# A change to a kernel

A Trainium2 kernel in raw Bass. Each change is traced through the code before it is run; then its result is given, and at the end why.

## The inputs

From the reference program:

~~~python
kernel_name = 'mk_cond_resid_d2_seqx_r2_a05498'
_drawn_inputs = setup_inputs
def setup_inputs(seed: int=0):
    np.random.seed(seed)
    _w = jnp.asarray
    def _rec_inputs():
        import jax
        import jax.numpy as jnp
        _rk = jax.random.key(seed)
        x = -0.000125 + 0.9999 * jax.random.normal(jax.random.fold_in(_rk, 1), (32, 128, 512), jnp.float32)
        _lenS = 128 - jax.random.randint(jax.random.fold_in(_rk, 7), (32,), 0, max(1, 128 // 4) + 1, jnp.int32)
        _lenS2 = 128 - jax.random.randint(jax.random.fold_in(_rk, 8), (32,), 0, max(1, 128 // 4) + 1, jnp.int32)
        cond_1024 = -0.00493535 + 1.00056 * jax.random.normal(jax.random.fold_in(_rk, 11), (32, 512), jnp.float32)
        return (x, cond_1024)
    x, cond_1024 = _rec_inputs()
    def _L0_cond_setup():
        import jax, jax.numpy as jnp
        import numpy as np
        N, T, D, H = (64, 256, 512, 512)
        key = jax.random.key(seed)
        k1, k2, k3, k4 = jax.random.split(key, 4)
        x = jax.random.normal(k1, (N, T, D), dtype=jnp.float32)
        h0 = jax.random.normal(k2, (N, H), dtype=jnp.float32)
        Wx = jax.random.normal(k3, (D, H), dtype=jnp.float32) / np.sqrt(D)
        Wh = jax.random.normal(k4, (H, H), dtype=jnp.float32) / np.sqrt(H)
        b = jnp.zeros((H,), dtype=jnp.float32)
        return {'x': x, 'h0': h0, 'Wx': Wx, 'Wh': Wh, 'b': b}
    _L0_cond_all = _L0_cond_setup()
    _L0_cond_in = {k: v for k, v in _L0_cond_all.items() if k in ('Wx', 'Wh', 'b')}
    del _L0_cond_all
    def _L1_cond_setup():
        import jax, jax.numpy as jnp
        import numpy as np
        import math
        N, T, D, H = (64, 256, 512, 512)
        key = jax.random.key(seed)
        k1, k2, k3, k4 = jax.random.split(key, 4)
        x = jax.random.normal(k1, (N, T, D), dtype=jnp.float32)
        h0 = jax.random.normal(k2, (N, H), dtype=jnp.float32)
        Wx = jax.random.normal(k3, (D, 4 * H), dtype=jnp.float32) / math.sqrt(D)
        Wh = jax.random.normal(k4, (H, 4 * H), dtype=jnp.float32) / math.sqrt(H)
        b = jnp.zeros((4 * H,), dtype=jnp.float32)
        return {'x': x, 'h0': h0, 'Wx': Wx, 'Wh': Wh, 'b': b}
    _L1_cond_all = _L1_cond_setup()
    _L1_cond_in = {k: v for k, v in _L1_cond_all.items() if k in ('Wx', 'Wh', 'b')}
    del _L1_cond_all
    return {'x': x, 'cond_1024': cond_1024, 'L0_cond_Wx': _L0_cond_in['Wx'], 'L0_cond_Wh': _L0_cond_in['Wh'], 'L0_cond_b': _L0_cond_in['b'], 'L1_cond_Wx': _L1_cond_in['Wx'], 'L1_cond_Wh': _L1_cond_in['Wh'], 'L1_cond_b': _L1_cond_in['b']}
def setup_inputs(seed=0):
    import zlib
    import numpy as np
    out = dict(_drawn_inputs(seed))
    spreads = {'L0_cond_b': (0.0, 0.1), 'L1_cond_b': (0.0, 0.295)}
    factors = {}
    for name, (base, spread) in spreads.items():
        noise = np.random.default_rng([zlib.crc32(name.encode()), seed]).standard_normal(out[name].shape)
        drawn = base * np.exp(spread * noise) if base else spread * noise
        out[name] = jnp.asarray(drawn.astype(out[name].dtype))
    for name, factor in factors.items():
        out[name] = (out[name] * factor).astype(out[name].dtype)
    return out
~~~

## The kernel

This version passes the check below.

~~~python
from contextlib import ExitStack
import concourse.bass as bass
from concourse import mybir
ALU = mybir.AluOpType
ACT = mybir.ActivationFunctionType
F32 = mybir.dt.float32
F32R = mybir.dt.float32r
F16 = mybir.dt.float16
I32 = mybir.dt.int32
P = 128
TG = 4
STAGES = 5
DMA = 16
H_SCALE = 2.0 ** 14
def rnn_lstm_kernel(nc, x, h0, WxR, WhR, bR, WxL, WhL, bL, out):
    B, T, D = x.shape
    H = WhR.shape[0]
    J = H // P
    G = WhL.shape[1] // H
    GU = G * P
    NG = T // TG
    assert D == H and B * J == P and TG * B == P and J == TG and GU == 512
    ctx = ExitStack()
    with ctx:
        def sb(name, shape, dt=F32):
            return ctx.enter_context(nc.sbuf_tensor(name, shape, dt))
        def bank(name):
            return ctx.enter_context(nc.psum_tensor(name, [P, 512], F32))
        def sem(name):
            return ctx.enter_context(nc.semaphore(name))
        def flat(t):
            return t[:, :, :].rearrange("p a n -> p (a n)")
        wxl_hi = sb("wxl_hi", [P, J, G * H], F32R)
        wxl_lo = sb("wxl_lo", [P, J, G * H], F32R)
        whl = sb("whl", [P, J, G * H])
        wxr_hi = sb("wxr_hi", [P, J, H], F32R)
        wxr_lo = sb("wxr_lo", [P, J, H], F32R)
        whr = sb("whr", [P, J, H])
        bias_l = sb("bias_l", [P, J, G, P])
        bias_r = sb("bias_r", [P, H])
        ident = sb("ident", [P, P])
        x_rows = [sb("x_rows0", [P, D]), sb("x_rows1", [P, D])]
        xT_hi = sb("xT_hi", [P, J, P], F32R)
        xT_lo = sb("xT_lo", [P, J, P], F32R)
        xT = sb("xT", [P, J, TG, B])
        yT = sb("yT", [P, J, TG, B])
        yT_hi = sb("yT_hi", [P, J, P], F32R)
        yT_lo = sb("yT_lo", [P, J, P], F32R)
        xr_sliced = [sb("xr_sliced0", [P, TG, P]), sb("xr_sliced1", [P, TG, P])]
        xl_sliced = [sb("xl_sliced0", [P, TG, GU]), sb("xl_sliced1", [P, TG, GU])]
        x_sliced = sb("x_sliced", [P, TG, P])
        y_sliced = [sb("y_sliced0", [P, TG, P]), sb("y_sliced1", [P, TG, P])]
        result = sb("result", [P, TG, P])
        h0_sliced = sb("h0_sliced", [P, P])
        pre_r = sb("pre_r", [P, P])
        h_r = sb("h_r", [P, P])
        hT_r = sb("hT_r", [P, J, B])
        pre_l = sb("pre_l", [P, GU])
        gates = sb("gates", [P, GU])
        fc = sb("fc", [P, P])
        ig = sb("ig", [P, P])
        c = sb("c", [P, P])
        tanh_c = sb("tanh_c", [P, P])
        h_l = sb("h_l", [P, P])
        hT_hi = sb("hT_hi", [P, P], F16)
        hT_lo = sb("hT_lo", [P, P], F16)
        h0T = sb("h0T", [P, P])
        peaks = sb("peaks", [P, 8])
        peaks_all = sb("peaks_all", [P, 8])
        scales = sb("scales", [P, 16])
        peak, power, inverse, scale, unscale = (scales[:, 2 * i:2 * i + 2] for i in range(5))
        w_col, h0_col = slice(0, 1), slice(1, 2)
        stage = xl_sliced + [sb("stage2", [P, TG, GU]), sb("stage3", [P, TG, GU])]
        WXR_STAGE, WXL_STAGE = 0, [1, 2, 3, 0]
        HIGH_AT = {(1, 1): 0, (1, 2): 1, (2, 0): 2, (2, 1): 3}
        LOW_AT = {(1, 1): 0, (1, 2): 1}
        LOW_ON_POOL = {(2, 0): 2, (2, 1): 2, (2, 2): 3, (2, 3): 3}
        MAX_AT = {(2, 1): [0], (2, 2): [1], (2, 3): [2, 3]}
        WHL_ORDER = [3, 2, 1, 0]
        WHL_HIGH_AT = {(3, 0): [0, 1], (3, 1): [2], (3, 2): [3]}
        WHL_LOW_AT = {(3, 1): [0], (3, 2): [1], (3, 3): [2, 3]}
        whl_place = {3: flat(stage[3]), 2: flat(stage[2]), 1: whl[:, 3, :], 0: whl[:, 2, :]}
        def whl_part(k, part):
            return whl_place[k].bitcast(F16)[:, part * G * H:(part + 1) * G * H]
        ps_l = bank("ps_l")
        ps_r = bank("ps_r")
        ps_tr = bank("ps_tr")
        ps_tl = bank("ps_tl")
        ps_xt = bank("ps_xt")
        ps_xr = bank("ps_xr")
        ps_xl = [bank("ps_xl0"), bank("ps_xl1")]
        s_h0 = sem("h0_loaded")
        s_wxr = sem("wxr_loaded")
        s_whr = sem("whr_loaded")
        s_wxl = [sem(f"wxl_loaded{k}") for k in range(J)]
        s_whl = [sem(f"whl_loaded{k}") for k in range(J)]
        s_bias_r = sem("bias_r_loaded")
        s_bias_l = sem("bias_l_loaded")
        s_ident0 = sem("ident_zeroed")
        s_ident = sem("ident_ready")
        s_c0 = sem("c_zeroed")
        w_hi = sem("weights_high")
        w_split = sem("weights_split")
        w_split_pool = sem("weights_split_pool")
        x_rows_in = [sem("x_rows_in0"), sem("x_rows_in1")]
        x_sliced_in = sem("x_sliced_in")
        x_T = sem("x_transposed")
        xT_high = sem("xT_high")
        xT_split = sem("xT_split")
        xT_whole = sem("xT_whole")
        xr_mm = sem("xr_product")
        xr_out = sem("xr_evacuated")
        rnn_mm = sem("rnn_product")
        rnn_pre = sem("rnn_preactivation")
        rnn_h = sem("rnn_h")
        rnn_T = sem("rnn_h_transposed")
        rnn_hT = sem("rnn_hT")
        y_done = sem("y_step")
        yT_done = sem("yT_step")
        yT_high = sem("yT_high")
        yT_split = sem("yT_split")
        xl_mm = sem("xl_product")
        xl_out = sem("xl_evacuated")
        lstm_mm = sem("lstm_product")
        lstm_pre = sem("lstm_preactivation")
        lstm_act = sem("lstm_activation")
        lstm_fc = sem("lstm_products_of_c")
        lstm_c = sem("lstm_c")
        lstm_h = sem("lstm_h")
        lstm_T = sem("lstm_h_transposed")
        lstm_hT_hi = sem("lstm_hT_high")
        lstm_hT_lo = sem("lstm_hT_low")
        h0T_kept = sem("h0T_kept")
        peak_sem = sem("peaks_taken")
        peaks_sem = sem("peaks_of_all_partitions")
        scale_sem = sem("scale_steps")
        whl_high = sem("whl_high")
        whl_split = sem("whl_split")
        out_done = sem("out_step")
        stored = sem("out_stored")
        SCALE_READY = 9
        FIRST_FULL, LAST_FULL = STAGES, NG - 4
        def schedule(eng, step):
            for n in range(FIRST_FULL):
                step(n, n)
            assert (LAST_FULL + 1 - FIRST_FULL) % 2 == 0
            with eng.Fori(FIRST_FULL, LAST_FULL, 2) as n:
                step(n, FIRST_FULL)
                step(n + 1, FIRST_FULL + 1)
            for n in range(LAST_FULL + 1, NG + STAGES - 1):
                step(n, n)
        def works(at, stage_of):
            return 0 <= at - stage_of < NG
        def wait(eng, s, value):
            if not (isinstance(value, int) and value <= 0):
                eng.wait_ge(s, value)
        def sliced_dram(t, first):
            v = t.rearrange("b t (j u) -> j b t u", j=J)
            return [v[j, :, bass.ds(first, TG), :] for j in range(J)]
        block = ctx.enter_context(nc.Block())
        @block.sync
        def _(sp):
            def load_x_rows(group, parity):
                src = x[:, bass.ds(group * TG, TG), :].rearrange("b t d -> t b d")
                sp.dma_start(x_rows[parity][:, :], src).then_inc(x_rows_in[parity], DMA)
            def load_x_sliced(group):
                for j, src in enumerate(sliced_dram(x, group * TG)):
                    sp.dma_start(x_sliced[j * B:(j + 1) * B, :, :], src).then_inc(x_sliced_in, DMA)
            def load_wxl(k):
                sp.dma_start(flat(stage[WXL_STAGE[k]]), WxL[k * P:(k + 1) * P, :]).then_inc(s_wxl[k], DMA)
            def load_whl(k):
                sp.dma_start(whl[:, k, :], WhL[k * P:(k + 1) * P, :]).then_inc(s_whl[k], DMA)
            def store(group):
                sp.wait_ge(out_done, TG * (group + 1))
                for j, dst in enumerate(sliced_dram(out, group * TG)):
                    sp.dma_start(dst, result[j * B:(j + 1) * B, :, :]).then_inc(stored, DMA)
            load_x_rows(0, 0)
            for j in range(J):
                sp.dma_start(h0_sliced[j * B:(j + 1) * B, :], h0[:, j * P:(j + 1) * P]).then_inc(s_h0, DMA)
            sp.dma_start(stage[WXR_STAGE][:, :, :], WxR.rearrange("(k p) n -> p k n", p=P)).then_inc(s_wxr, DMA)
            load_x_rows(1, 1)
            sp.dma_start(bias_r[:, :], bass.AP(tensor=bR.tensor, offset=0, ap=[[0, P], [1, H]])).then_inc(s_bias_r, DMA)
            sp.dma_start(whr[:, :, :], WhR.rearrange("(k p) n -> p k n", p=P)).then_inc(s_whr, DMA)
            load_x_sliced(0)
            for k in range(J - 1):
                load_wxl(k)
            sp.wait_ge(w_split, 1)
            load_wxl(J - 1)
            def body(n, at):
                if works(at, 1) and at > 1:
                    sp.wait_ge(y_done, (n - 1) * TG)
                    load_x_sliced(n - 1)
                if works(at, 4):
                    store(n - 4)
                if works(at + 2, 0):
                    sp.wait_ge(x_T, J * (n + 1))
                    load_x_rows(n + 2, at % 2)
                if at == 0:
                    for k in range(J):
                        load_whl(k)
                if at == 1:
                    for j in range(J):
                        sp.dma_start(bias_l[:, j, :, :], bass.AP(tensor=bL.tensor, offset=j * P,
                                                                 ap=[[0, P], [H, G], [1, P]])).then_inc(s_bias_l, DMA)
            schedule(sp, body)
            sp.wait_ge(stored, DMA * J * NG)
        def per_step(step):
            def body(n, at):
                for t in range(TG):
                    step(n, at, t)
            return body
        @block.gpsimd
        def _(pool):
            nc.gpsimd.memset(ident[:, :], 0.0).then_inc(s_ident0, 1)
            pool.wait_ge(s_ident0, 1)
            nc.gpsimd.affine_select(out=ident[:, :], in_=ident[:, :], compare_op=ALU.not_equal, fill=1.0, base=0,
                                    pattern=[[-1, P]], channel_multiplier=1).then_inc(s_ident, 1)
            def step(n, at, t):
                if works(at, 4):
                    s = (n - 4) * TG + t
                    if t == 0:
                        wait(pool, stored, DMA * J * (n - 4))
                    pool.wait_ge(lstm_h, s + 1)
                    nc.gpsimd.tensor_tensor(result[:, t, :], y_sliced[at % 2][:, t, :], h_l[:, :], ALU.add).then_inc(out_done, 1)
                if works(at, 2):
                    s = (n - 2) * TG + t
                    if t == 0:
                        pool.wait_ge(x_sliced_in, DMA * J * (n - 1))
                    if works(at, 4):
                        pool.wait_ge(out_done, (n - 4) * TG + t + 1)
                    pool.wait_ge(rnn_h, s + 1)
                    nc.gpsimd.tensor_tensor(y_sliced[at % 2][:, t, :], x_sliced[:, t, :], h_r[:, :], ALU.add).then_inc(y_done, 1)
                    if t == 0:
                        pool.wait_ge(xT_whole, n - 1)
                        wait(pool, yT_split, n - 2)
                    pool.wait_ge(rnn_hT, s + 2)
                    nc.gpsimd.tensor_tensor(yT[:, :, t, :], xT[:, :, t, :], hT_r[:, :, :], ALU.add).then_inc(yT_done, 1)
                if (at, t) in LOW_ON_POOL:
                    k = LOW_ON_POOL[at, t]
                    pool.wait_ge(w_hi, k + 2)
                    for quarter in (0, 1) if (at, t - 1) not in LOW_ON_POOL or LOW_ON_POOL[at, t - 1] != k else (2, 3):
                        cols = slice(quarter * H, (quarter + 1) * H)
                        nc.gpsimd.tensor_tensor(wxl_lo[:, k, cols], flat(stage[WXL_STAGE[k]])[:, cols],
                                                wxl_hi[:, k, cols].bitcast(F32), ALU.subtract).then_inc(w_split_pool, 1)
                if at == 2 and t == TG - 1:
                    pool.wait_ge(peak_sem, J + 1)
                    nc.gpsimd.partition_all_reduce(peaks_all[:, 0:J + 1], peaks[:, 0:J + 1], P,
                                                   bass.bass_isa.ReduceOp.max).then_inc(peaks_sem, 1)
                if t == TG - 1:
                    if works(at, 1):
                        pool.wait_ge(xT_split, n)
                        if works(at, 2):
                            pool.wait_ge(yT_done, (n - 1) * TG)
                        nc.gpsimd.tensor_tensor(xT[:, :, :, :].rearrange("p k t b -> p (k t b)"),
                                                xT_hi[:, :, :].bitcast(F32).rearrange("p k m -> p (k m)"),
                                                xT_lo[:, :, :].bitcast(F32).rearrange("p k m -> p (k m)"),
                                                ALU.add).then_inc(xT_whole, 1)
            schedule(pool, per_step(step))
        @block.scalar
        def _(act):
            def split_high(loaded, src, dst):
                act.wait_ge(loaded, DMA)
                nc.scalar.activation(dst, src, ACT.Copy).then_inc(w_hi, 1)
            split_high(s_wxr, flat(stage[WXR_STAGE]), flat(wxr_hi))
            act.wait_ge(rnn_T, 1)
            nc.scalar.activation(hT_r[:, :, :].rearrange("p k b -> p (k b)"), ps_tr[:, 0:P], ACT.Copy).then_inc(rnn_hT, 1)
            def step(n, at, t):
                if works(at, 4):
                    s = (n - 4) * TG + t
                    act.wait_ge(lstm_pre, 2 * s + 1)
                    nc.scalar.activation(gates[:, 0:2 * P], pre_l[:, 0:2 * P], ACT.Sigmoid).then_inc(lstm_act, 1)
                    act.wait_ge(lstm_pre, 2 * s + 2)
                    nc.scalar.activation(gates[:, 3 * P:GU], pre_l[:, 3 * P:GU], ACT.Tanh).then_inc(lstm_act, 1)
                    nc.scalar.activation(gates[:, 2 * P:3 * P], pre_l[:, 2 * P:3 * P], ACT.Sigmoid).then_inc(lstm_act, 1)
                    act.wait_ge(lstm_c, s + 1)
                    nc.scalar.activation(tanh_c[:, :], c[:, :], ACT.Tanh).then_inc(lstm_act, 1)
                if works(at, 2):
                    s = (n - 2) * TG + t
                    act.wait_ge(rnn_pre, s + 1)
                    wait(act, y_done, s)
                    nc.scalar.activation(h_r[:, :], pre_r[:, :], ACT.Tanh).then_inc(rnn_h, 1)
                    act.wait_ge(rnn_T, s + 2)
                    wait(act, yT_done, s)
                    nc.scalar.activation(hT_r[:, :, :].rearrange("p k b -> p (k b)"), ps_tr[:, 0:P],
                                         ACT.Copy).then_inc(rnn_hT, 1)
                if (at, t) in HIGH_AT:
                    k = HIGH_AT[at, t]
                    split_high(s_wxl[k], flat(stage[WXL_STAGE[k]]), wxl_hi[:, k, :])
                for i in WHL_HIGH_AT.get((at, t), []):
                    act.wait_ge(scale_sem, SCALE_READY)
                    wait(act, whl_split, i - 1)
                    nc.scalar.activation(whl_part(WHL_ORDER[i], 0), whl[:, WHL_ORDER[i], :], ACT.Copy,
                                         scale=scale[:, w_col]).then_inc(whl_high, 1)
                if t == TG - 1:
                    if works(at, 2):
                        act.wait_ge(yT_done, (n - 1) * TG)
                        if works(at, 3):
                            act.wait_ge(xl_mm, (n - 2) * J)
                        nc.scalar.activation(yT_hi[:, :, :].rearrange("p k m -> p (k m)"),
                                             yT[:, :, :, :].rearrange("p k t b -> p (k t b)"), ACT.Copy).then_inc(yT_high, 1)
                    if works(at, 0):
                        act.wait_ge(x_T, (n + 1) * J)
                        if works(at, 1):
                            act.wait_ge(xT_whole, n)
                        nc.scalar.activation(xT_hi[:, :, :].rearrange("p k m -> p (k m)"), ps_xt[:, :],
                                             ACT.Copy).then_inc(xT_high, 1)
            schedule(act, per_step(step))
        @block.vector
        def _(dve):
            nc.vector.memset(c[:, :], 0.0).then_inc(s_c0, 1)
            def split_low(src, high, dst):
                return nc.vector.tensor_tensor(dst, src, high.bitcast(F32), ALU.subtract)
            dve.wait_ge(w_hi, 1)
            split_low(flat(stage[WXR_STAGE]), flat(wxr_hi), flat(wxr_lo)).then_inc(w_split, 1)
            dve.wait_ge(s_h0, DMA * J)
            nc.vector.tensor_reduce(peaks[:, J:J + 1], h0_sliced[:, :], mybir.AxisListType.X, ALU.max,
                                    apply_absolute_value=True).then_inc(peak_sem, 1)
            dve.wait_ge(rnn_hT, 1)
            nc.vector.tensor_copy(h0T[:, :], hT_r[:, :, :].rearrange("p k b -> p (k b)")).then_inc(h0T_kept, 1)
            def find_scales():
                count = [0]
                def then(ins):
                    count[0] += 1
                    ins.then_inc(scale_sem, 1)
                    dve.wait_ge(scale_sem, count[0])
                dve.wait_ge(peaks_sem, 1)
                then(nc.vector.tensor_reduce(peak[:, w_col], peaks_all[:, 0:J], mybir.AxisListType.X, ALU.max))
                then(nc.vector.tensor_scalar(peak[:, w_col], peak[:, w_col], 2.0 ** -100, None, ALU.max))
                then(nc.vector.tensor_scalar(peak[:, h0_col], peaks_all[:, J:J + 1], 1.0, None, ALU.max))
                then(nc.vector.tensor_scalar(power.bitcast(I32), peak.bitcast(I32), 0x7F800000, None, ALU.bitwise_and))
                then(nc.vector.tensor_scalar(inverse[:, w_col], power[:, w_col], 2.0 ** -14, None, ALU.mult))
                then(nc.vector.tensor_scalar(inverse[:, h0_col], power[:, h0_col], 2.0 / H_SCALE, None, ALU.mult))
                then(nc.vector.reciprocal(scale, inverse))
                then(nc.vector.tensor_scalar(unscale[:, w_col], inverse[:, w_col], 1.0 / H_SCALE, None, ALU.mult))
                then(nc.vector.tensor_tensor(unscale[:, h0_col], inverse[:, w_col], inverse[:, h0_col], ALU.mult))
                assert count[0] == SCALE_READY
            def split_hT(src, factor):
                nc.vector.tensor_scalar(hT_hi[:, :], src, factor, None, ALU.mult).then_inc(lstm_hT_hi, 1)
            def split_hT_rest(src, factor):
                nc.vector.scalar_tensor_tensor(out=hT_lo[:, :], in0=src, scalar=factor, in1=hT_hi[:, :],
                                               op0=ALU.mult, op1=ALU.subtract).then_inc(lstm_hT_lo, 1)
            def prepare(at, t):
                if (at, t) in LOW_AT:
                    k = LOW_AT[at, t]
                    dve.wait_ge(w_hi, k + 2)
                    split_low(flat(stage[WXL_STAGE[k]]), wxl_hi[:, k, :], wxl_lo[:, k, :]).then_inc(w_split, 1)
                for k in MAX_AT.get((at, t), []):
                    dve.wait_ge(s_whl[k], DMA)
                    nc.vector.tensor_reduce(peaks[:, k:k + 1], whl[:, k, :], mybir.AxisListType.X, ALU.max,
                                            apply_absolute_value=True).then_inc(peak_sem, 1)
                if at == 3 and t == 0:
                    find_scales()
                for i in WHL_LOW_AT.get((at, t), []):
                    dve.wait_ge(whl_high, i + 1)
                    nc.vector.scalar_tensor_tensor(
                        out=whl_part(WHL_ORDER[i], 1), in0=whl[:, WHL_ORDER[i], :], scalar=scale[:, w_col],
                        in1=whl_part(WHL_ORDER[i], 0), op0=ALU.mult, op1=ALU.subtract).then_inc(whl_split, 1)
            def step(n, at, t):
                if works(at, 4):
                    s = (n - 4) * TG + t
                    first = at == 4 and t == 0
                    if first:
                        dve.wait_ge(s_c0, 1)
                    if t == 0:
                        dve.wait_ge(xl_out, J * (n - 3))
                    dve.wait_ge(lstm_mm, s + 1)
                    for half in (0, 1):
                        cols = slice(half * 2 * P, (half + 1) * 2 * P)
                        nc.vector.scalar_tensor_tensor(
                            out=pre_l[:, cols], in0=ps_l[:, cols], scalar=unscale[:, h0_col if first else w_col],
                            in1=xl_sliced[at % 2][:, t, cols], op0=ALU.mult, op1=ALU.add).then_inc(lstm_pre, 1)
                    dve.wait_ge(lstm_act, 4 * s + 1)
                    nc.vector.tensor_tensor(fc[:, :], gates[:, P:2 * P], c[:, :], ALU.mult).then_inc(lstm_fc, 1)
                    dve.wait_ge(lstm_act, 4 * s + 2)
                    nc.vector.tensor_tensor(ig[:, :], gates[:, 0:P], gates[:, 3 * P:GU], ALU.mult).then_inc(lstm_fc, 1)
                    dve.wait_ge(lstm_fc, 2 * s + 2)
                    nc.vector.tensor_tensor(c[:, :], fc[:, :], ig[:, :], ALU.add).then_inc(lstm_c, 1)
                if works(at, 2):
                    s = (n - 2) * TG + t
                    if t == 0:
                        dve.wait_ge(xr_out, 2 * (n - 1))
                    dve.wait_ge(rnn_mm, s + 1)
                    nc.vector.tensor_tensor(pre_r[:, :], ps_r[:, 0:P], xr_sliced[at % 2][:, t, :], ALU.add).then_inc(rnn_pre, 1)
                if at > 1:
                    prepare(at, t)
                if works(at, 4):
                    s = (n - 4) * TG + t
                    dve.wait_ge(lstm_act, 4 * s + 4)
                    wait(dve, out_done, s)
                    nc.vector.tensor_tensor(h_l[:, :], gates[:, 2 * P:3 * P], tanh_c[:, :], ALU.mult).then_inc(lstm_h, 1)
                    dve.wait_ge(lstm_T, s + 1)
                    split_hT(ps_tl[:, 0:P], H_SCALE)
                    dve.wait_ge(lstm_hT_hi, s + 2)
                    split_hT_rest(ps_tl[:, 0:P], H_SCALE)
                if works(at, 3):
                    if at == 3 and t == 0:
                        dve.wait_ge(s_bias_l, DMA * J)
                    dve.wait_ge(xl_mm, (n - 3) * J + t + 1)
                    for q in range(TG):
                        rows = slice(q * B, (q + 1) * B)
                        done = nc.vector.tensor_tensor(
                            xl_sliced[(at - 3) % 2][t * B:(t + 1) * B, q, :], ps_xl[t % 2][rows, :],
                            bias_l[rows, t, :, :].rearrange("p g u -> p (g u)"), ALU.add)
                    done.then_inc(xl_out, 1)
                if works(at, 1) and t % 2 == 0:
                    if at == 1 and t == 0:
                        dve.wait_ge(s_bias_r, DMA)
                    dve.wait_ge(xr_mm, (n - 1) * 2 + t // 2 + 1)
                    for j in (t, t + 1):
                        for q in range(TG):
                            rows, cols = slice(q * B, (q + 1) * B), slice(j * P, (j + 1) * P)
                            done = nc.vector.tensor_tensor(xr_sliced[(at - 1) % 2][j * B:(j + 1) * B, q, :],
                                                           ps_xr[rows, cols], bias_r[rows, cols], ALU.add)
                    done.then_inc(xr_out, 1)
                if at == 1:
                    prepare(at, t)
                if at == 3 and t == TG - 1:
                    dve.wait_ge(h0T_kept, 1)
                    split_hT(h0T[:, :], scale[:, h0_col])
                    dve.wait_ge(lstm_hT_hi, 1)
                    split_hT_rest(h0T[:, :], scale[:, h0_col])
                if t == TG - 1:
                    if works(at, 2):
                        dve.wait_ge(yT_high, n - 1)
                        split_low(yT[:, :, :, :].rearrange("p k t b -> p (k t b)"),
                                  yT_hi[:, :, :].rearrange("p k m -> p (k m)"),
                                  yT_lo[:, :, :].rearrange("p k m -> p (k m)")).then_inc(yT_split, 1)
                    if works(at, 0):
                        dve.wait_ge(xT_high, n + 1)
                        split_low(ps_xt[:, :], xT_hi[:, :, :].rearrange("p k m -> p (k m)"),
                                  xT_lo[:, :, :].rearrange("p k m -> p (k m)")).then_inc(xT_split, 1)
            schedule(dve, per_step(step))
        @block.tensor
        def _(pe):
            def recurrent(ps, hT, w, cols):
                for k in range(J):
                    for j in range(J):
                        last = nc.tensor.matmul(ps[j * B:(j + 1) * B, 0:cols], hT[:, k, :], w(k, j),
                                                start=(k == 0), stop=(k == J - 1))
                return last
            def recurrent_split(low_count):
                for h_part, w_part in ((0, 0), (0, 1), (1, 0)):
                    if h_part == 1:
                        pe.wait_ge(lstm_hT_lo, low_count)
                    for k in range(J):
                        for j in range(J):
                            last = nc.tensor.matmul(
                                ps_l[j * B:(j + 1) * B, :], (hT_hi, hT_lo)[h_part][:, k * B:(k + 1) * B],
                                gate_slice(whl_part(k, w_part), j),
                                start=(h_part == w_part == 0 and k == 0), stop=(h_part == 1 and k == J - 1))
                return last
            def whr_slice(k, j):
                return whr[:, k, j * P:(j + 1) * P]
            def gate_slice(w, j):
                return w.rearrange("p (g j u) -> p j g u", j=J, u=P)[:, j, :, :]
            def input_product(ps, hi, lo, w_high, w_low, k):
                nc.tensor.matmul(ps, hi, w_high, start=(k == 0), stop=False)
                nc.tensor.matmul(ps, lo, w_high, start=False, stop=False)
                return nc.tensor.matmul(ps, hi, w_low, start=False, stop=(k == J - 1))
            def xl_tile(k, j):
                return input_product(ps_xl[j % 2][:, :], yT_hi[:, k, :], yT_lo[:, k, :],
                                     gate_slice(wxl_hi[:, k, :], j), gate_slice(wxl_lo[:, k, :], j), k)
            pe.wait_ge(s_ident, 1)
            pe.wait_ge(s_h0, DMA * J)
            nc.tensor.transpose(ps_tr[:, 0:P], h0_sliced[:, :], ident[:, :]).then_inc(rnn_T, 1)
            def step(n, at, t):
                if works(at, 4):
                    s = (n - 4) * TG + t
                    if at == 4 and t == 0:
                        pe.wait_ge(whl_split, J)
                    pe.wait_ge(lstm_hT_hi, s + 1)
                    recurrent_split(s + 1).then_inc(lstm_mm, 1)
                if works(at, 2):
                    s = (n - 2) * TG + t
                    if at == 2 and t == 0:
                        pe.wait_ge(s_whr, DMA)
                    pe.wait_ge(rnn_hT, s + 1)
                    recurrent(ps_r, hT_r, whr_slice, P).then_inc(rnn_mm, 1)
                if works(at, 3):
                    if at == 3 and t == 0:
                        pe.wait_ge(w_split, 1 + len(LOW_AT))
                        pe.wait_ge(w_split_pool, 2 * len(LOW_ON_POOL))
                    if t == 0:
                        pe.wait_ge(yT_split, n - 2)
                    if at > 3 or t >= 2:
                        pe.wait_ge(xl_out, (n - 3) * J + t - 1)
                    for k in range(J - 1):
                        xl_tile(k, t)
                if works(at, 2):
                    pe.wait_ge(rnn_h, s + 1)
                    nc.tensor.transpose(ps_tr[:, 0:P], h_r[:, :], ident[:, :]).then_inc(rnn_T, 1)
                if works(at, 4):
                    pe.wait_ge(lstm_h, (n - 4) * TG + t + 1)
                    nc.tensor.transpose(ps_tl[:, 0:P], h_l[:, :], ident[:, :]).then_inc(lstm_T, 1)
                if works(at, 3):
                    xl_tile(3, t).then_inc(xl_mm, 1)
                if works(at, 1) and t % 2 == 0:
                    if at == 1 and t == 0:
                        pe.wait_ge(w_split, 1)
                    if t == 0:
                        pe.wait_ge(xT_split, n)
                    wait(pe, xr_out, (n - 1) * 2 + t // 2)
                    cols = slice(t * P, (t + 2) * P)
                    for k in range(J):
                        last = input_product(ps_xr[:, cols], xT_hi[:, k, :], xT_lo[:, k, :],
                                             wxr_hi[:, k, cols], wxr_lo[:, k, cols], k)
                    last.then_inc(xr_mm, 1)
                if works(at, 0):
                    if t == 0:
                        pe.wait_ge(x_rows_in[at % 2], (n - at % 2 + 2) * (DMA // 2))
                        wait(pe, xT_split, n)
                    nc.tensor.transpose(ps_xt[:, t * P:(t + 1) * P], x_rows[at % 2][:, t * P:(t + 1) * P], ident[:, :]
                                        ).then_inc(x_T, 1)
            schedule(pe, per_step(step))
_INS = ["x", "cond_1024", "L0_cond_Wx", "L0_cond_Wh", "L0_cond_b", "L1_cond_Wx", "L1_cond_Wh", "L1_cond_b"]
def kernel(**inputs):
    import numpy as np
    import concourse.bacc as bacc
    from concourse.bass_utils import run_bass_kernel_spmd
    nc = bacc.Bacc("TRN2", target_bir_lowering=False, num_devices=1)
    arrays, args = {}, []
    for name in _INS:
        a = np.ascontiguousarray(inputs[name])
        arrays[f"in_{name}"] = a
        args.append(nc.dram_tensor(f"in_{name}", a.shape, mybir.dt.from_np(a.dtype), kind="ExternalInput").ap())
    shape = inputs["x"].shape
    out = nc.dram_tensor("out_0", shape, F32, kind="ExternalOutput").ap()
    rnn_lstm_kernel(nc, *args, out)
    r = run_bass_kernel_spmd(nc, [arrays], core_ids=[0])
    return r.results[0]["out_0"]
~~~

## The check

Each version is built for the chip and then run in the instruction-level simulator with its race detector on. The run must end, and the outputs must be finite and agree with the reference within bounds. A version can fail by a data race, a semaphore race, a deadlock, NaN or inf, wrong values, a read of memory that it has not written, or a refusal by the build. The simulator fills memory that was never written with NaN and refuses most reads of bytes that still belong to an earlier tile. The race detector takes semaphore waits and drains, with what follows from them, as order. Queue order serves between TensorE's matmuls and transposes, except in the row-tile case below; on another engine it does not order a compute instruction's write after an earlier compute instruction's read, whatever the distance. It also counts as data races, when nothing orders them, two engines on one PSUM bank and 32-partition quadrant, reads included; two matmuls from different row tiles of one tiling mode into one bank and quadrant; and two Pool instructions in which different Q7 cores both read or both write the same 16 partitions, the cores being counted from each operand's start partition. A wait on an engine's compute instruction covers its earlier compute instructions. Most reads of SBUF or PSUM bytes last written under another tensor's name are refused, padding included.

## Change 1, to the kernel above

~~~diff
--- before.py
+++ after.py
@@ -72,14 +72,19 @@
         w_col, h0_col = slice(0, 1), slice(1, 2)
         stage = xl_sliced + [sb("stage2", [P, TG, GU]), sb("stage3", [P, TG, GU])]
         WXR_STAGE, WXL_STAGE = 0, [1, 2, 3, 0]
+        WXR_HALVES = 2
+        WXR_SECOND_AT = (1, 0)
         HIGH_AT = {(1, 1): 0, (1, 2): 1, (2, 0): 2, (2, 1): 3}
-        LOW_AT = {(1, 1): 0, (1, 2): 1}
+        LOW_AT = {(1,3):0,(2,0):1}
         LOW_ON_POOL = {(2, 0): 2, (2, 1): 2, (2, 2): 3, (2, 3): 3}
         MAX_AT = {(2, 1): [0], (2, 2): [1], (2, 3): [2, 3]}
+        H0_AT = (3, 1)
         WHL_ORDER = [3, 2, 1, 0]
         WHL_HIGH_AT = {(3, 0): [0, 1], (3, 1): [2], (3, 2): [3]}
         WHL_LOW_AT = {(3, 1): [0], (3, 2): [1], (3, 3): [2, 3]}
         whl_place = {3: flat(stage[3]), 2: flat(stage[2]), 1: whl[:, 3, :], 0: whl[:, 2, :]}
+        def wxr_half(w, half):
+            return w[:, :, half * H // 2:(half + 1) * H // 2]
         def whl_part(k, part):
             return whl_place[k].bitcast(F16)[:, part * G * H:(part + 1) * G * H]
         ps_l = bank("ps_l")
@@ -184,7 +189,7 @@
             load_x_sliced(0)
             for k in range(J - 1):
                 load_wxl(k)
-            sp.wait_ge(w_split, 1)
+            sp.wait_ge(w_split, WXR_HALVES)
             load_wxl(J - 1)
             def body(n, at):
                 if works(at, 1) and at > 1:
@@ -237,7 +242,7 @@
                     nc.gpsimd.tensor_tensor(yT[:, :, t, :], xT[:, :, t, :], hT_r[:, :, :], ALU.add).then_inc(yT_done, 1)
                 if (at, t) in LOW_ON_POOL:
                     k = LOW_ON_POOL[at, t]
-                    pool.wait_ge(w_hi, k + 2)
+                    pool.wait_ge(w_hi, WXR_HALVES + k + 1)
                     for quarter in (0, 1) if (at, t - 1) not in LOW_ON_POOL or LOW_ON_POOL[at, t - 1] != k else (2, 3):
                         cols = slice(quarter * H, (quarter + 1) * H)
                         nc.gpsimd.tensor_tensor(wxl_lo[:, k, cols], flat(stage[WXL_STAGE[k]])[:, cols],
@@ -261,7 +266,9 @@
             def split_high(loaded, src, dst):
                 act.wait_ge(loaded, DMA)
                 nc.scalar.activation(dst, src, ACT.Copy).then_inc(w_hi, 1)
-            split_high(s_wxr, flat(stage[WXR_STAGE]), flat(wxr_hi))
+            def split_wxr_high(half):
+                split_high(s_wxr, *(wxr_half(w, half) for w in (stage[WXR_STAGE], wxr_hi)))
+            split_wxr_high(0)
             act.wait_ge(rnn_T, 1)
             nc.scalar.activation(hT_r[:, :, :].rearrange("p k b -> p (k b)"), ps_tr[:, 0:P], ACT.Copy).then_inc(rnn_hT, 1)
             def step(n, at, t):
@@ -283,6 +290,8 @@
                     wait(act, yT_done, s)
                     nc.scalar.activation(hT_r[:, :, :].rearrange("p k b -> p (k b)"), ps_tr[:, 0:P],
                                          ACT.Copy).then_inc(rnn_hT, 1)
+                if (at, t) == WXR_SECOND_AT:
+                    split_wxr_high(1)
                 if (at, t) in HIGH_AT:
                     k = HIGH_AT[at, t]
                     split_high(s_wxl[k], flat(stage[WXL_STAGE[k]]), wxl_hi[:, k, :])
@@ -310,8 +319,10 @@
             nc.vector.memset(c[:, :], 0.0).then_inc(s_c0, 1)
             def split_low(src, high, dst):
                 return nc.vector.tensor_tensor(dst, src, high.bitcast(F32), ALU.subtract)
-            dve.wait_ge(w_hi, 1)
-            split_low(flat(stage[WXR_STAGE]), flat(wxr_hi), flat(wxr_lo)).then_inc(w_split, 1)
+            def split_wxr_low(half):
+                dve.wait_ge(w_hi, half + 1)
+                split_low(*(wxr_half(w, half) for w in (stage[WXR_STAGE], wxr_hi, wxr_lo))).then_inc(w_split, 1)
+            split_wxr_low(0)
             dve.wait_ge(s_h0, DMA * J)
             nc.vector.tensor_reduce(peaks[:, J:J + 1], h0_sliced[:, :], mybir.AxisListType.X, ALU.max,
                                     apply_absolute_value=True).then_inc(peak_sem, 1)
@@ -340,9 +351,11 @@
                 nc.vector.scalar_tensor_tensor(out=hT_lo[:, :], in0=src, scalar=factor, in1=hT_hi[:, :],
                                                op0=ALU.mult, op1=ALU.subtract).then_inc(lstm_hT_lo, 1)
             def prepare(at, t):
+                if (at, t) == WXR_SECOND_AT:
+                    split_wxr_low(1)
                 if (at, t) in LOW_AT:
                     k = LOW_AT[at, t]
-                    dve.wait_ge(w_hi, k + 2)
+                    dve.wait_ge(w_hi, WXR_HALVES + k + 1)
                     split_low(flat(stage[WXL_STAGE[k]]), wxl_hi[:, k, :], wxl_lo[:, k, :]).then_inc(w_split, 1)
                 for k in MAX_AT.get((at, t), []):
                     dve.wait_ge(s_whl[k], DMA)
@@ -350,6 +363,11 @@
                                             apply_absolute_value=True).then_inc(peak_sem, 1)
                 if at == 3 and t == 0:
                     find_scales()
+                if (at, t) == H0_AT:
+                    dve.wait_ge(h0T_kept, 1)
+                    split_hT(h0T[:, :], scale[:, h0_col])
+                    dve.wait_ge(lstm_hT_hi, 1)
+                    split_hT_rest(h0T[:, :], scale[:, h0_col])
                 for i in WHL_LOW_AT.get((at, t), []):
                     dve.wait_ge(whl_high, i + 1)
                     nc.vector.scalar_tensor_tensor(
@@ -381,7 +399,7 @@
                         dve.wait_ge(xr_out, 2 * (n - 1))
                     dve.wait_ge(rnn_mm, s + 1)
                     nc.vector.tensor_tensor(pre_r[:, :], ps_r[:, 0:P], xr_sliced[at % 2][:, t, :], ALU.add).then_inc(rnn_pre, 1)
-                if at > 1:
+                if at != 1 or t == 0:
                     prepare(at, t)
                 if works(at, 4):
                     s = (n - 4) * TG + t
@@ -412,13 +430,8 @@
                             done = nc.vector.tensor_tensor(xr_sliced[(at - 1) % 2][j * B:(j + 1) * B, q, :],
                                                            ps_xr[rows, cols], bias_r[rows, cols], ALU.add)
                     done.then_inc(xr_out, 1)
-                if at == 1:
+                if at == 1 and t > 0:
                     prepare(at, t)
-                if at == 3 and t == TG - 1:
-                    dve.wait_ge(h0T_kept, 1)
-                    split_hT(h0T[:, :], scale[:, h0_col])
-                    dve.wait_ge(lstm_hT_hi, 1)
-                    split_hT_rest(h0T[:, :], scale[:, h0_col])
                 if t == TG - 1:
                     if works(at, 2):
                         dve.wait_ge(yT_high, n - 1)
@@ -478,7 +491,7 @@
                     recurrent(ps_r, hT_r, whr_slice, P).then_inc(rnn_mm, 1)
                 if works(at, 3):
                     if at == 3 and t == 0:
-                        pe.wait_ge(w_split, 1 + len(LOW_AT))
+                        pe.wait_ge(w_split, WXR_HALVES + len(LOW_AT))
                         pe.wait_ge(w_split_pool, 2 * len(LOW_ON_POOL))
                     if t == 0:
                         pe.wait_ge(yT_split, n - 2)
@@ -495,11 +508,11 @@
                 if works(at, 3):
                     xl_tile(3, t).then_inc(xl_mm, 1)
                 if works(at, 1) and t % 2 == 0:
-                    if at == 1 and t == 0:
-                        pe.wait_ge(w_split, 1)
+                    if at == 1:
+                        pe.wait_ge(w_split, t // 2 + 1)
                     if t == 0:
                         pe.wait_ge(xT_split, n)
-                    wait(pe, xr_out, (n - 1) * 2 + t // 2)
+                    wait(pe, xr_out, (n - 1) * 2 + t // 2 - 1)
                     cols = slice(t * P, (t + 2) * P)
                     for k in range(J):
                         last = input_product(ps_xr[:, cols], xT_hi[:, k, :], xT_lo[:, k, :],
~~~

### Trace

**Step 1: hunks in order.**
- Constants: `WXR_HALVES = 2`, `WXR_SECOND_AT = (1, 0)`, `LOW_AT` moved to (1,3) and (2,0), `H0_AT = (3, 1)`, and helper `wxr_half` (column halves of 256).
- SP: the wait before `load_wxl(J - 1)` becomes `w_split >= 2`.
- Pool: the low splits of WxL wait `w_hi >= WXR_HALVES + k + 1`.
- ACT: WxR high part split into two activations, the second at (1,0).
- DVE: WxR low part likewise. The `LOW_AT` waits are renumbered, the h0 split moves from the end of (3,3) to (3,1) inside `prepare`, and `prepare` at (1,0) now comes before the xr evacuation.
- PE: `w_split` thresholds change; the `xr_out` wait before the WxR product loses one. This touches `ps_xr`, one PSUM bank.

**Step 2: w_hi numbering.** Does each wait mean the right producer? ACT issues `split_wxr_high(0)` → 1, half 1 at (1,0) → 2, then k=0 at (1,1) → 3, k=1 at (1,2) → 4, k=2 at (2,0) → 5, k=3 at (2,1) → 6. DVE waits `half + 1`, that is 1 and 2, then `WXR_HALVES + k + 1` = 3 for k=0 at (1,3) and 4 for k=1 at (2,0). Pool waits 5 and 6 for k=2 and k=3. All six agree.

**Step 3: w_split numbering.** Increments come from DVE only: 1 (WxR half 0), 2 (half 1 at (1,0)), 3 (k=0), 4 (k=1). PE at (3,0) waits `WXR_HALVES + len(LOW_AT)` = 4; `w_split_pool` still reaches 2·4 = 8. The product at (1,0) reads columns 0:256 and waits 1; at (1,2) it reads 256:512 and waits `t // 2 + 1` = 2. The weight bytes are therefore written before they are read.

**Step 4: can the SP wait deadlock?** SP holds at `w_split >= 2` until DVE reaches (1,0). Getting there needs `xT_high >= 1`, which needs `x_T` = 4, which needs x_rows0 and ident. PE at (1,0) needs x_rows1. WxR, h0, both x_rows groups, bias_r and WxL k=0..2 are all queued before the SP wait. No engine needs WhL, bias_l or WxL k=3 before that increment: the earliest such waits, DVE's for WhL k=0 and ACT's for the k=3 split, are at (2,1). No cycle.

**Step 5: overwriting stage 0.** `load_wxl(3)` writes stage[0], still holding WxR. DVE's half-1 subtract is the last reader and gives `w_split` = 2; it had waited `w_hi >= 2`, which covers both ACT reads. The load is ordered after every reader.

**Step 6: stage 2 and the later LOW_AT.** WxL k=1 sits in stage[2], read by DVE at (2,0). `whl_place[2]` reuses that memory from ACT at (3,0), after `scale_sem >= 9`, which DVE increments in `find_scales` at (3,0), later in its queue. Stage[3] was read by Pool before `peaks_sem`, which `find_scales` awaits. Both reuses are ordered.

**Step 7: the h0 split at (3,1).** `find_scales` at (3,0) waits each of its own steps through `scale_sem`, so `scale[:, h0_col]` is final. `hT_hi` and `hT_lo` have no earlier reader; PE first uses them at (4,0) after `whl_split >= J` and `lstm_hT_hi >= 1`. The wait `lstm_hT_hi >= 1` between the two DVE instructions moved with them. It closes.

**Step 8: wxr_half operands.** stage[0] is [128, 4, 512] F32, and `wxr_hi`/`wxr_lo` are [128, 4, 512] F32R. Each half is [128, 4, 256] with matching shapes, and `high.bitcast(F32)` keeps the element size. Legal on ACT and DVE.

**Step 9: the weakened `xr_out` wait.** Does anything still order the PE writes against the DVE reads of `ps_xr`? Before: `(n - 1) * 2 + t // 2`, requiring every earlier half evacuated. Now the value is one smaller.

`ps_xr = bank("ps_xr")` is [P, 512] F32, 2048 bytes per partition, so columns 0:256 and 256:512 lie in one bank. Both products write all 128 partitions, hence all four quadrants. The Trainium skill's PSUM page says disjoint columns do not help: a TensorE write and a VectorE read in one bank and quadrant collide, and safety is counted by bank and quadrant.

First trip, n = 1:
- t = 0: the value is -1, so `wait` emits nothing; nothing used the bank before. PE writes columns 0:256 and increments `xr_mm` to 1.
- DVE at (1,0): `prepare` first, giving `w_split` = 2; then it waits `xr_mm >= 1` and issues eight `tensor_tensor` reads of `ps_xr[rows, cols]` for j = 0, 1; the last gives `xr_out` = 1.
- t = 2: `w_split >= 2` is met by an instruction earlier than those eight reads. The `xr_out` value is 0 + 1 - 1 = 0, so `wait` emits nothing. PE writes columns 256:512.

**Step 10: another order at at = 1?** Between those two products PE issues the transposes of `works(at, 0)`. At t = 0 it waits `x_rows_in[1] >= 16` and `xT_split >= 1`; that `xT_split` comes from DVE at the end of at = 0, before the reads. t = 1 has no wait. `works(1, 2)`, `works(1, 3)` and `works(1, 4)` are false, so no `rnn_h` wait exists. Nothing puts the eight reads before the second product.

The overlap is also likely in time: DVE has already passed its half-1 split when it begins reading, so PE needs only its transposes before the next matmuls.

**Step 11: later trips.** At n = 2, t = 0 the value is 1, though two evacuations are needed. There PE has just waited `rnn_h >= 1`, which follows `rnn_pre` from DVE at (2,0), queued after both evacuations of at = 1. At n = 2, t = 2, `rnn_h >= 3` follows DVE's `rnn_pre` at t = 2, queued after the t = 0 evacuation. The same holds for a middle trip in the loop and for the last xr trip, n = 32, since `works(at, 2)` is still true. The hole is at (1,2) only.

**Step 12: weighing.** Semaphore numbers, staging reuse and the moved h0 split hold. The removed unit in the `xr_out` wait leaves the second WxR product of group 0 unordered with DVE's evacuation of the first half in the same bank and all quadrants. That is missing order on every schedule. No deadlock or refusal precedes it, and the columns are disjoint, so values are not the first complaint. The forecast is a data race on `ps_xr` at n = 1, t = 2.

Verdict before the run: it fails with a data race (chance of passing: 4 in 100).

### Result

The version failed with a data race.

~~~text
PsumBankConflict: PSUM bank conflict (core 0): DVE READ(ps_xr) and the earlier PE WRITE(ps_xr) both use PSUM bank 5, partitions 0-31, and nothing orders them: the earlier instruction is PE instruction #31 and engine DVE is only synchronized with PE instructions through #17.
Prior Instruction I-2876 :  PE Matmult out=[dt.float32@ps_xr_set+256:[[512, 128], [1, 256]]] in=[dt.float32r@wxr_lo_set+1792:[[2048, 128], [1, 256]], dt.float32r@xT_hi_set+384:[[512, 128], [1, 128]]] start_tensor_calc=False stop_tensor_calc=True tile_size=(128, 128) tile_position=(0, 0)  update:S[xr_product]++1
Current Instruction I-1464 : DVE TensorTensor wait:S[xr_product]>=1 out=[dt.float32@xr_sliced0_set:[[512, 32], [1, 128]]] in=[dt.float32@ps_xr_set:[[512, 32], [1, 128]], dt.float32@bias_r_set:[[512, 32], [1, 128]]] op=AluOpType.add 
~~~

## Trying a fix

Step 9 found it. PE #17 closes the first product, which `xr_product>=1` covers; #31 is the second product's last matmul, at `ps_xr_set+256` in bank 5, beside DVE's read. PE needs its old `xr_out` count back; thresholds elsewhere still match.

~~~diff
--- before.py
+++ after.py
@@ -513,5 +513,5 @@
                     if t == 0:
                         pe.wait_ge(xT_split, n)
-                    wait(pe, xr_out, (n - 1) * 2 + t // 2 - 1)
+                    wait(pe, xr_out, (n - 1) * 2 + t // 2)
                     cols = slice(t * P, (t + 2) * P)
                     for k in range(J):
~~~

At n = 1, t = 2 PE now waits `xr_out >= 1`, given by the last of the eight reads, so no read meets the second product. DVE reaches that count after `w_hi >= 2` and `xr_mm >= 1`, neither of which needs the second product: no cycle. At n = 2 the counts 2 and 3 come from evacuations DVE reaches likewise. A fault hidden behind the first, in the moved splits, remains the small risk. Chance of passing: 94 in 100.

The patched version passed the check.

The run confirms that the full `xr_out` count clears the conflict and that no second fault appears, with the halves and both moved splits kept; it was not run on a chip. The patch cures the fault. It gives up the overlap of group 0's second product with the first evacuation. In later groups the unit adds no order, since `rnn_h` already supplies it. No other threshold printed needs mending.

## Why change 1 failed

The deciding rule is the Trainium skill's PSUM page: two engines may not use one bank and quadrant at once, disjoint columns included. Before the change, `wait(pe, xr_out, (n - 1) * 2 + t // 2)` gave 1 at n = 1, t = 2, and that alone held the second product behind the first evacuation. That page measured TensorE writes against VectorE reads there as `PSUM_COLLISION`, with mostly wrong data read. A chip would be exposed to this whenever the two overlap.

The trace in hindsight. Steps 9 and 10 decided it and hold: one found the vanished wait, the other closed the remaining routes. Step 11's claim that later groups are held through `rnn_h` is supported by the code, but the failing run stopped at group 0 and the patched version has the full count, so no run tested it alone. Steps 2 to 8, on the renumbered semaphores, staging reuse, the moved h0 split and the operand shapes, agree with the patched version, which keeps all those edits, the moved `LOW_AT` entries included, and passed.

To carry over. When a wait on PSUM evacuation is lowered, evaluate it for the first groups, where it can vanish. Then ask whether the next matmul shares a bank and quadrant with the unread part, disjoint columns included, and, if it does, whether another wait still orders the two.
